# A change to a kernel

A Trainium2 kernel in raw Bass. Each change is traced through the code before it is run; then its result is given, and at the end why.

## The inputs

The reference program's inputs, by name, type and shape:

~~~text
L0_attn_x: float32 [4, 256, 256]
L0_attn_norm1_w: float32 [256]
L0_attn_left_W: float32 [256, 256]
L0_attn_left_b: float32 [256]
L0_attn_right_W: float32 [256, 256]
L0_attn_right_b: float32 [256]
L0_attn_conv_w: float32 [4, 256]
L0_attn_conv_b: float32 [256]
L0_attn_ga_W: float32 [256, 256]
L0_attn_ga_b: float32 [256]
L0_attn_gx_W: float32 [256, 256]
L0_attn_gx_b: float32 [256]
L0_attn_a_param: float32 [256]
L0_attn_out_W: float32 [256, 256]
L0_attn_out_b: float32 [256]
L0_attn_norm2_w: float32 [256]
L0_attn_up1_W: float32 [256, 768]
L0_attn_up1_b: float32 [768]
L0_attn_up2_W: float32 [256, 768]
L0_attn_up2_b: float32 [768]
L0_attn_down_W: float32 [768, 256]
L0_attn_down_b: float32 [256]
L0_ffn_gate_w: float32 [256, 8]
L0_ffn_w1: float32 [8, 256, 1024]
L0_ffn_b1: float32 [8, 1024]
L0_ffn_w2: float32 [8, 1024, 256]
L0_ffn_b2: float32 [8, 256]
L0_c: float32 [4, 256]
L0_wmod: float32 [256, 1536]
~~~

## The kernel

This version passes the check below. Parts that the changes do not touch are left out, as marked.

~~~python
from contextlib import ExitStack
import concourse.bass as bass
from concourse import mybir
ALU = mybir.AluOpType
ACT = mybir.ActivationFunctionType
F32 = mybir.dt.float32
F32R = mybir.dt.float32r
I32 = mybir.dt.int32
BF16 = mybir.dt.bfloat16
# ... lines 10 to 15 stand in the diff
    def take(self, key, drains=1, bank=None):
        b = self.next if bank is None else bank
        self.next = (b + 1) % 8
        self.filled[b] += 1
        self.at[key] = (b, self.filled[b], self.drained[b])
        self.drained[b] += drains
    def loop(self, key, bank):
        self.at[key] = (bank, self.filled[bank], self.drained[bank])
class Steps:
    def __init__(self, engine, sem):
        self.engine, self.sem, self.n = engine, sem, 0
    def mark(self, ins):
        ins.then_inc(self.sem, 1)
        self.n += 1
        return self.n
    def need(self, n):
        self.engine.wait_ge(self.sem, n)
    def link(self, ins):
        self.need(self.mark(ins))
def adaln_block(nc, I, out):
    B, S, D = I["L0_attn_x"].shape
    H = I["L0_attn_left_W"].shape[1]
    F = I["L0_attn_up1_W"].shape[1]
    _, E = I["L0_ffn_gate_w"].shape
    FE = I["L0_ffn_w1"].shape[2]
    T = B * S
    NH = T // HT
    TT = T // P
    TH = HT // P
    BH = HT // S
    KD, KH, KF, KE = D // P, H // P, F // P, FE // P
    TAPS = I["L0_attn_conv_w"].shape[0]
    PAD = TAPS - 1
# ... lines 49 to 57 left out
    order = Order()
    for key in ["cT", "mod_a", ("xh", 0, 0), ("xh", 0, 1), ("ms", 0), "vec", ("rb", 0), ("xh", 1, 0), ("xh", 1, 1)]:
        order.take(key, drains=2 if key[0] in ("xh", "rb") else 1)
# ... lines 61 to 77 left out
    for key in ["mod_b", "gb", "b1"]:
# ... lines 79 to 81 left out
    order.take(("busy", 6), drains=0)
    order.take(("ms2", 0))
    order.take(("busy", 4), drains=0)
    order.take(("rb2", 0), drains=2)
    order.take(("busy", 5), drains=0)
    order.take("gate_sums")
    def take_up(hf, m):
        order.take(("up1", hf, m))
# ... lines 90 to 96 stand in the diff
    def take_xh2(hf):
        for dt in range(KD):
            order.take(("xh2", hf, dt), drains=2)
    def take_biases(hf):
        for p in range(2):
            order.take(("b2", hf, p))
    def take_h2t(hf):
        for p in range(2):
            order.take(("h2t", hf, p))
# ... lines 106 to 113 left out
    order.take(("rb2", 1), drains=2)
    take_up(0, 4)
    for dt in range(KD):
        order.take(("xr", 1, dt))
    take_up(0, 5)
# ... lines 119 to 150 stand in the diff
    ctx = ExitStack()
    with ctx:
        sem = lambda n: ctx.enter_context(nc.semaphore(n))
        bank = [ctx.enter_context(nc.psum_tensor(f"bank{b}", [P, HT], F32)) for b in range(8)]
        filled = [sem(f"bank_filled{b}") for b in range(8)]
        drained = [sem(f"bank_drained{b}") for b in range(8)]
        SA, CA, GA, SB, CB, GB = range(6)
        top = [(nc.sbuf_base + 31) // 32 * 32]
        def at(name, off, shape, dt=F32):
            return nc.alloc_sbuf_tensor_at(name, [P, *shape], dt, offset=off)
# ... lines 161 to 164 left out
        def new(name, shape, dt=F32):
            n = 4
            for s in shape:
                n *= s
            return at(name, region(n), shape, dt)
        ident = new("ident", [P])
# ... lines 171 to 177 left out
        small = new("small", [64])
        c_row = new("c_row", [D])
        cT = new("cT", [KD, B])
        gate_w = new("gate_w", [KD, E])
        b2_row = new("b2_row", [D])
        stat = new("stat", [TT, 6])
        mv = new("mv", [TT, 2])
        std = new("std", [TT])
# ... lines 186 to 192 stand in the diff
        overflow = new("overflow", [1], I32)
        slot_a, slot_b = new("slot_a", [TT], I32), new("slot_b", [TT], I32)
        EXTRA = E + 2
        DX = D + EXTRA
        blank = new("blank", [(CAP + P - 1) // P, EXTRA])
# ... lines 198 to 200 left out
        gate_by_batch, shift_by_batch = [rt[:, n].rearrange("p t e -> p (t e)").rearrange("p (k b e) -> p k b e", k=KD, b=B) for n in (4, 8)]
        gate_sums = new("gate_sums", [2, B, E])
        centred = new("centred", [TH])
        o_xT = top[0]
        xT = new("xT", [KD, T])
        hT = new("hT", [KD, T])
# ... lines 207 to 225 left out
        TB = KD * T * 4
# ... lines 227 to 231 left out
        v_hi, v_lo = at("v_hi", o_r1, [KF, T], F32R), at("v_lo", o_r1 + 3 * TB, [KF, T], F32R)
        HB = HT * 4
        o_t = region(12 * HB)
        tmp = at("tmp", o_t, [12, HT])
        g_tile = [tmp[:, k, :] for k in (0, 1, 8, 9)]
        v_tile = [tmp[:, 4, :], tmp[:, 5, :], v_more[:, 0, :], v_more[:, 1, :]]
# ... lines 238 to 240 left out
        xhat = at("xhat", o_t + 6 * HB, [TT, D])
        o_rbuf = region(max(4 * BH * (S + PAD), TT * DX) * 4)
        rbuf = at("rbuf", o_rbuf, [4, BH, S + PAD])
        e_raw1 = at("e_raw1", o_raw, [EPACK])
        e_raw2 = at("e_raw2", o_raw + EB, [EPACK])
# ... lines 246 to 252 stand in the diff
        g_hi = at("g_hi", o_r1, [KE, T], F32R)
        g_lo = at("g_lo", o_r1 + KE * T * 4, [KE, T], F32R)
        g_raw = at("g_raw", o_r1 + 2 * KE * T * 4, [4, HT])
        acc = at("acc", o_xT, [TT, D])
        assert 2 * KE * T * 4 + 4 * HB <= 2 * KF * T * 4 + 12 * HB
        w1_hi, w1_lo, w2_hi, w2_lo = [], [], [], []
# ... lines 259 to 287 left out
        def C(name, k=0):
            return cols[:, row[name] + k:row[name] + k + 1]
        def M(which, dt, b):
            return mod[:, 2 * which + dt, b:b + 1]
# ... lines 292 to 296 left out
        x_in = [sem(f"x_in{h}") for h in range(NH)]
        vec_in, c_in, ffn_in = sem("vec_in"), sem("c_in"), sem("ffn_in")
        wmod_in, wmod2_in, wmod3_in, vec2_in = sem("wmod_in"), sem("wmod2_in"), sem("wmod3_in"), sem("vec2_in")
        a_in = [sem(f"a_in_{n}") for n, _ in first]
# ... lines 301 to 306 left out
        mv_done, std_done, xhat_done = sem("mv_done"), sem("std_done"), sem("xhat_done")
        square_done, rinv_done = sem("square_done"), sem("rinv_done")
        n_hi_done, n_lo_done = sem("n_hi_done"), sem("n_lo_done")
        conv_done = sem("conv_done")
# ... lines 311 to 317 stand in the diff
        overflow_done, slots_done = sem("overflow_done"), sem("slots_done")
        rest_done = sem("rest_done")
        marks_done, blank_done, blank_in = sem("marks_done"), sem("blank_done"), sem("blank_in")
        table_in, base_in, spare_in = sem("table_in"), sem("base_in"), sem("spare_in")
        meta_in, gb_in = [sem(f"meta_in{e}") for e in range(E)], [sem(f"gb_in{s}") for s in range(2)]
        rows_filled = sem("rows_filled")
        a_scattered, b_scattered = [sem(f"a_scattered{h}") for h in range(NH)], [sem(f"b_scattered{h}") for h in range(NH)]
        xe_in = [sem(f"xe_in{s}") for s in range(2)]
        xe_hi_done, xe_lo_done = sem("xe_hi_done"), sem("xe_lo_done")
        own_hi_done, own_lo_done = sem("own_hi_done"), sem("own_lo_done")
        y_added = [sem(f"y_added{s}") for s in range(2)]
# ... lines 329 to 335 left out
        dve_step, pool_step = sem("dve_step"), sem("pool_step")
        acc_done = sem("acc_done")
# ... lines 338 to 344 stand in the diff
        gb_table = nc.dram_tensor("gb_table", (B, D), F32, kind="Internal").ap()
        def overflowed(engine):
            engine.wait_ge(overflow_done, 1)
            return engine.value_load(overflow[0:1, 0:1], min_val=0, max_val=1)
# ... lines 349 to 355 left out
        def _(sp):
# ... lines 357 to 394 left out
            sp.dma_start(gb_table, c_row[0:B, :]).then_inc(table_in, 16)
            sp.wait_ge(table_in, 16)
            sp.dma_start(gbb[:].rearrange("p b d -> p (b d)"),
                         gb_table.rearrange("(o b) d -> o (b d)", o=1).to_broadcast([P, B * D])).then_inc(gbb_in, 16)
# ... lines 399 to 401 left out
            with sp.If(ov == 0):
                def rows_of(buf, e, room):
                    r = buf[e * room:e * room + CAP]
                    return r[0:whole].rearrange("(k p) d -> p k d", p=P), r[whole:CAP].rearrange("(c o) d -> c o d", o=1)
                def load_x(e):
                    a, b = rows_of(x_rows[:, 0:D], e, T)
                    sp.dma_start(xe_tok[e % 2][:, 0:ST - 1, :], a).then_inc(xe_in[e % 2], 16)
                    sp.dma_start(xe_tok[e % 2][0:LAST, ST - 1:ST, :], b).then_inc(xe_in[e % 2], 16)
                    a, b = rows_of(x_rows[:, D:DX], e, T)
                    sp.dma_start(meta[:, e, 0:ST - 1, :], a).then_inc(meta_in[e], 16)
                    sp.dma_start(meta[0:LAST, e, ST - 1:ST, :], b).then_inc(meta_in[e], 16)
                for hf in range(NH):
                    sp.wait_ge(a_scattered[hf], 16 * TH)
                load_x(0)
                for hf in range(NH):
                    sp.wait_ge(b_scattered[hf], 16 * TH)
                load_x(1)
                sp.wait_ge(rest_done, TT // 2)
                sp.dma_start(out_view, x2_tok[:]).then_inc(base_in, 16)
                b5, turned, _ = order.at[("rest", 1)]
# ... lines 422 to 429 left out
                        load_w2(e + 2)
                for s in range(2):
                    sp.wait_ge(y_added[s], 16 * ST * (E // 2))
            with sp.Else():
                for hf in range(NH):
                    sp.wait_ge(a_scattered[hf], 16 * TH)
                    sp.wait_ge(b_scattered[hf], 16 * TH)
                sp.wait_ge(w1_hi_done, 2)
                sp.wait_ge(w2_hi_done, 1)
                load_w1(0)
# ... lines 440 to 450 left out
                sp.wait_ge(stored, 16 * NH)
        @block.tensor
        def _(pe):
            def begin(key):
                b, _, need = order.at[key]
                if need:
                    pe.wait_ge(drained[b], need)
                return b, bank[b]
            def end(ins, b):
                ins.then_inc(filled[b], 1)
            def until_drained(key, times=1):
                b, _, before_ = order.at[key]
                pe.wait_ge(drained[b], before_ + times)
# ... lines 464 to 535 left out
            def stay_busy(key, w, n):
                b, ps = begin(key)
                for k in range(n):
                    ins = nc.tensor.matmul(ps[:], w[:, 0:P], w[:, 0:HT], start=True, stop=True)
                end(ins, b)
# ... lines 541 to 591 left out
            def up(hf, m):
                pe.wait_ge(n_hi_done, KD * (hf + 1))
                pe.wait_ge(n_lo_done, KD * (hf + 1))
                product(("up1", hf, m), wm(0, KD)(m), split_of(n_hi, n_lo, hf), KD)
                product(("up2", hf, m), wm(1, KD)(m), split_of(n_hi, n_lo, hf), KD)
            def down(hf, dts=range(KD)):
                wm_ready(3)
                for dt in dts:
                    w, v = wm(2, KF)(dt), split_of(v_hi, v_lo, hf)
                    b, ps = begin(("down", hf, dt))
                    for c in range(KF):
                        pe.wait_ge(v_hi_done, KF * hf + c + 1)
                        pe.wait_ge(v_lo_done, KF * hf + c + 1)
# ... lines 605 to 607 left out
            def to_tokens(key, hf, src):
                for p in range(2):
                    b, ps = begin((key, hf, p))
                    for q in range(2):
                        for dt in range(KD):
                            t = hf * TH + 2 * p + q
# ... lines 614 to 634 stand in the diff
                    transposes(("xh2", hf, dt), lambda j: xhat2[:, j, dt * P:(dt + 1) * P], TH, P)
            def h2_to_tokens(hf):
                for dt in range(KD):
                    until_drained(("xh2", hf, dt), 2)
                to_tokens("h2t", hf, hT)
            def places(hf):
                pe.wait_ge(consts2_done, 3)
                pe.wait_ge(sel_done, hf + 1)
                sel = sel_16
                b, ps = begin(("places", hf))
                t0 = hf * TH
                nc.tensor.matmul(ps[:, 0:TH * E], earlier[:], sel[:, t0:t0 + TH, :].rearrange("p t e -> p (t e)"), start=True, stop=False)
                nc.tensor.matmul(ps[:, TH * E:(TH + 1) * E], all_ones[:], sel[:, t0 + TH - 1, :], start=False, stop=False)
                for t in range(t0 + TH - 1):
                    a = max(t + 1 - t0, 0)
                    n = TH + 1 - a
                    ins = nc.tensor.matmul(ps[:, a * E:(a + n) * E].rearrange("p (t e) -> p t e", e=E), all_ones[:],
                                           sel[:, t:t + 1, :].to_broadcast([P, n, E]), start=False, stop=(t == t0 + TH - 2))
                end(ins, b)
            def turn_weights(hf):
                pe.wait_ge(top_done, 3 * hf + 3)
                b, ps = begin(("cwT", hf))
                for j in range(TH):
                    ins = nc.tensor.transpose(ps[0:E, j * P:(j + 1) * P], rt[:, 5, hf * TH + j, :], ident[:])
                end(ins, b)
# ... lines 660 to 675 left out
            up(0, 4)
            x_blocks("xr", 1, x_tok)
            up(0, 5)
# ... lines 679 to 708 stand in the diff
                with pe.Fori(0, E) as e:
                    pe.wait_ge(e1_hi_done, e + 1)
                    pe.wait_ge(e1_lo_done, e + 1)
                    for n in range(NH * KE):
                        hf, f = n // KE, n % KE
                        b, _, need = order.at[("s1", n % 4)]
                        pe.wait_ge(drained[b], e * (NH * KE // 4) + need + n // 4)
# ... lines 716 to 721 left out
                    for t8 in range(TT):
# ... lines 723 to 726 left out
                        b, _, need = order.at[("rest", t8 % 4)]
# ... lines 728 to 790 left out
        def _(act):
            def full(key):
                b, n, _ = order.at[key]
                act.wait_ge(filled[b], n)
                return b, bank[b]
            def until_drained(key, times=1):
                b, _, before_ = order.at[key]
                act.wait_ge(drained[b], before_ + times)
# ... lines 799 to 809 left out
            def ln_root(n):
                hf = (n - 1) % NH
                act.wait_ge(mv_done, n)
                nc.scalar.activation(std[:, hf * TH:(hf + 1) * TH], mv[:, hf * TH:(hf + 1) * TH, 1], ACT.Sqrt,
                                     bias=eps_ln).then_inc(std_done, 1)
# ... lines 815 to 889 left out
            act.wait_ge(y_done, KH)
# ... lines 891 to 911 stand in the diff
                for dt in range(KD):
                    b, ps = full(("xh2", hf, dt))
                    for q in range(BH):
# ... lines 915 to 931 stand in the diff
                nc.scalar.activation(rt[:, 1, ts, :], rt[:, 0, ts, :], ACT.Exp).then_inc(exp_done, 1)
            def keep_weights(hf):
                b, ps = full(("cwT", hf))
                nc.scalar.activation(cwT[0:E, hs[hf]], ps[0:E, :], ACT.Copy).then_inc(drained[b], 1)
# ... lines 936 to 940 left out
            def w1_hi_of(e):
                act.wait_ge(raw1_in, (e + 1) * 16)
                nc.scalar.activation(w1_hi[e % 2][:], e_raw1[:].rearrange("p (k n) -> p k n", k=KD), ACT.Copy).then_inc(w1_hi_done, 1)
# ... lines 944 to 950 stand in the diff
                if n == 2:
# ... lines 952 to 955 left out
                if n == 4:
                    hi_of_n(1, ("rb2", 1))
# ... lines 958 to 978 stand in the diff
            keep_biases(1)
# ... lines 980 to 986 stand in the diff
                        nc.scalar.activation(n_hi[:, dt, hs[hf]], hT[:, dt, hs[hf]], ACT.Copy).then_inc(h2_hi, 1)
                act.wait_ge(rest_done, TT // 2)
                with act.Fori(0, E) as e:
# ... lines 990 to 993 left out
                    for n in range(NH * KE):
                        hf, f = n // KE, n % KE
                        b, base, before_ = order.at[("s1", n % 4)]
                        act.wait_ge(filled[b], e * (NH * KE // 4) + base + n // 4 + 1)
                        act.wait_ge(g_free, e * NH * KE + n + 1)
                        nc.scalar.activation(g_raw[:, n % 4, :], bank[b][:], ACT.Gelu,
                                             bias=b1_now[:, f:f + 1]).then_inc(drained[b], 1)
# ... lines 1001 to 1005 left out
            def x_hi(e):
                for dt in range(KD):
                    b, base, _ = order.at[("rest", dt)]
                    act.wait_ge(filled[b], e + base + 1)
                    nc.scalar.activation(xe_hi[e % 2][:, dt, :], bank[b][:, 0:CAP], ACT.Copy).then_inc(xe_hi_done, 1)
            def own_gelu(e, f):
                b, base, _ = order.at[("s1", f % 4)]
# ... lines 1013 to 1050 left out
        def _(dve):
            st = Steps(dve, dve_step)
            def full(key):
                b, n, _ = order.at[key]
                dve.wait_ge(filled[b], n)
                return b, bank[b]
            def until_drained(key, times=1):
                b, _, before_ = order.at[key]
                dve.wait_ge(drained[b], before_ + times)
# ... lines 1060 to 1067 left out
            def ln_stats(tile):
                for j, src in tile:
                    last = nc.vector.bn_stats(stat[:, j, :], src)
                st.link(last)
                for j, _ in tile:
                    last = nc.vector.bn_aggr(mv[:, j, :], stat[:, j, :])
                last.then_inc(mv_done, 1)
# ... lines 1075 to 1237 left out
            dve.sem_inc(gb_bounded, 1)
            def v_of(n):
                hf, m = n // KF, n % KF
                until_drained(("up1", hf, m))
                b, ps = full(("up2", hf, m))
                if n >= 4:
# ... lines 1244 to 1261 stand in the diff
                    b, ps = full(("x2t", hf, p))
                    tiles += [(hf * TH + 2 * p + q, ps[:, q * D:(q + 1) * D]) for q in range(2)]
                return tiles
            def second_norm(hf):
                tiles = x2_tiles(hf)
                ln_apply(tiles, xhat2, hf + 3, [order.at[("x2t", hf, p)][0] for p in range(2)], first=hf * TH)
                until_drained(("x2t", hf, 0))
                until_drained(("x2t", hf, 1))
                dve.sem_inc(xhat_done, 1)
            def token_logits(hf):
# ... lines 1272 to 1283 left out
                if hf:
                    inverse(hf)
                    nc.vector.scalar_tensor_tensor(out=centred[:], in0=mv[:, ts, 0], scalar=-1.0, in1=rstd[:, ts],
                                                   op0=ALU.mult, op1=ALU.mult).then_inc(centred_done, 1)
# ... lines 1288 to 1296 left out
            def choose(hf):
                ts = slice(hf * TH, (hf + 1) * TH)
                pe_ = rt[:, 0, ts, :]
                mine = pe_.rearrange("p t (e o) -> p t e o", o=1).to_broadcast([P, TH, E, E])
# ... lines 1301 to 1312 stand in the diff
                nc.vector.tensor_scalar(sel_16[:, ts, :], rank, 2.0, None, ALU.is_lt).then_inc(sel_done, 1)
                st.link(nc.vector.tensor_scalar(sel, rank, 2.0, None, ALU.is_lt))
            def centre(hf):
                ts = slice(hf * TH, (hf + 1) * TH)
                st.link(nc.vector.tensor_reduce(big[:, ts], rt[:, 0, ts, :], mybir.AxisListType.X, ALU.max))
                nc.vector.tensor_tensor(rt[:, 0, ts, :], rt[:, 0, ts, :], across(big[:, ts]), ALU.subtract).then_inc(top_done, 1)
            def weights(hf):
                ts = slice(hf * TH, (hf + 1) * TH)
                dve.wait_ge(exp_done, hf + 1)
                st.link(nc.vector.tensor_tensor(rt[:, 3, ts, :], rt[:, 6, ts, :], rt[:, 1, ts, :], ALU.mult))
                st.link(nc.vector.tensor_reduce(big[:, ts], rt[:, 3, ts, :], mybir.AxisListType.X, ALU.add))
                st.link(nc.vector.reciprocal(big[:, ts], big[:, ts]))
                nc.vector.tensor_tensor(h2_rows[:, ts, D:D + E], rt[:, 3, ts, :], across(big[:, ts]), ALU.mult).then_inc(top_done, 1)
                nc.vector.tensor_tensor(rt[:, 5, ts, :], rt[:, 3, ts, :], across(big[:, ts]), ALU.mult).then_inc(top_done, 1)
# ... lines 1327 to 1346 stand in the diff
                                        ALU.subtract).then_inc(w1_lo_done, 1)
            def w2_lo_of(e):
# ... lines 1349 to 1354 stand in the diff
                    b, ps = full("gate_sums")
                    nc.vector.tensor_copy(gate_sums[:], ps[:, 0:2 * B * E].rearrange("p (g b e) -> p g b e", g=2, b=B)).then_inc(drained[b], 1)
# ... lines 1357 to 1360 left out
                if n == 3:
                    rms_apply(("rb2", 1), 1, ("out", 1), "norm2_w")
# ... lines 1363 to 1394 stand in the diff
                for k in range(2):
# ... lines 1396 to 1402 stand in the diff
                    bits = biases[:, 2 * p:2 * p + 2, :]
                    st.link(nc.vector.tensor_tensor(bits, bits, h2_rows[:, 2 * p:2 * p + 2, 0:D], ALU.add))
                    st.link(nc.vector.tensor_tensor(bits, bits, g, ALU.mult))
                    nc.vector.tensor_tensor(x2_tok[:, 2 * p:2 * p + 2, :], x2_tok[:, 2 * p:2 * p + 2, :], bits, ALU.add).then_inc(rest_done, 1)
            dve.wait_ge(rest_done, TT // 2)
            at_branch = st.n
            ov = overflowed(dve)
            with dve.If(ov == 0):
                def x_lo(e):
                    for dt in range(KD):
                        b, base, _ = order.at[("rest", dt)]
                        dve.wait_ge(xe_hi_done, e * KD + dt + 1)
                        nc.vector.tensor_tensor(xe_lo[e % 2][:, dt, :], bank[b][:, 0:CAP], xe_hi[e % 2][:, dt, :].bitcast(F32), ALU.subtract).then_inc(xe_lo_done, 1)
# ... lines 1416 to 1419 left out
                def keep_y(e, k):
                    n = P if k < ST - 1 else LAST
                    b, base, _ = order.at[("rest", 2 + k % 2)]
# ... lines 1423 to 1453 left out
            with dve.Else():
# ... lines 1455 to 1460 left out
                with dve.Fori(0, E) as e:
# ... lines 1462 to 1467 left out
                    for t8 in range(TT):
                        b, base, before_ = order.at[("rest", t8 % 4)]
# ... lines 1470 to 1474 left out
                        dve.sem_inc(acc_turn, 1)
                for t in range(TT):
                    st.link(nc.vector.tensor_tensor(acc[:, t, :], acc[:, t, :], gbb[:, t * P // S, :], ALU.mult))
                    nc.vector.tensor_tensor(acc[:, t, :], acc[:, t, :], x2_tok[:, t, :], ALU.add).then_inc(acc_done, 1)
        @block.gpsimd
        def _(pool):
            hs = [slice(h * HT, (h + 1) * HT) for h in range(NH)]
            load_vectors(pool, names[1::2], vec2_in)
            nc.gpsimd.memset(ident[:], 0.0).then_inc(ident_done, 1)
            pool.wait_ge(ident_done, 1)
            nc.gpsimd.affine_select(out=ident[:], in_=ident[:], compare_op=ALU.not_equal, fill=1.0, base=0,
                                    pattern=[[-1, P]], channel_multiplier=1).then_inc(ident_done, 1)
            nc.gpsimd.memset(all_ones[:], 1.0).then_inc(consts2_done, 1)
            nc.gpsimd.memset(earlier[:], 1.0).then_inc(consts2_done, 1)
# ... lines 1489 to 1497 stand in the diff
            nc.gpsimd.iota(blank[:].bitcast(I32)[:, :, E:E + 1], [[P, ST], [1, 1]], base=T, channel_multiplier=1).then_inc(blank_done, 1)
            def until_drained(key, times=1):
                b, _, before_ = order.at[key]
                pool.wait_ge(drained[b], before_ + times)
            def lo(dst, whole, hi, done):
                nc.gpsimd.tensor_tensor(dst, whole, hi.bitcast(F32), ALU.subtract).then_inc(done, 1)
            pool.wait_ge(conv_done, NH * KH)
# ... lines 1505 to 1511 stand in the diff
            def scatter(t, slots_, done):
                nc.gpsimd.indirect_dma_start(x_rows, bass.IndirectOffsetOnAxis(ap=slots_[:, t:t + 1], axis=0), h2_rows[:, t, :], None).then_inc(done, 16)
            def to_experts(hf):
                for p in range(2):
                    until_drained(("h2t", hf, p))
                pool.wait_ge(top_done, 3 * hf + 2)
                pool.wait_ge(slots_done, 2 * hf + 1)
                for j in range(TH):
                    scatter(hf * TH + j, slot_a, a_scattered[hf])
                pool.wait_ge(slots_done, 2 * hf + 2)
                for j in range(TH):
                    scatter(hf * TH + j, slot_b, b_scattered[hf])
            pool.wait_ge(rows_filled, 16)
# ... lines 1525 to 1531 left out
            with pool.If(ov == 0):
                spans = [(k, P if k < ST - 1 else LAST) for k in range(ST)]
                ids = meta[:].bitcast(I32)
                def gather_gb(e):
                    pool.wait_ge(meta_in[e], 32)
                    if e >= 2:
                        for j, per in ((2, 2), (3, 1)):
                            b, _, before_ = order.at[("rest", j)]
# ... lines 1540 to 1543 left out
                def add_y(e):
                    if e >= 1:
                        pool.wait_ge(y_added[(e - 1) % 2], 16 * ST * ((e - 1) // 2 + 1))
                    for k, n in spans:
                        b, _, before_ = order.at[("rest", 2 + k % 2)]
                        pool.wait_ge(drained[b], before_ + e * (1 if k % 2 else 2) + k // 2 + 1)
                        nc.gpsimd.indirect_dma_start(out_rows, bass.IndirectOffsetOnAxis(ap=ids[0:n, e, k, E:E + 1], axis=0),
                                                     y_tok[e % 2][0:n, k, :], None, compute_op=ALU.add).then_inc(y_added[e % 2], 16)
# ... lines 1552 to 1554 left out
                for e in range(E):
                    add_y(e)
# ... lines 1557 to 1563 stand in the diff
                    lo(e1_lo[:], e_raw1[:].rearrange("p (k n) -> p k n", k=KD), e1_hi[:], e1_lo_done)
# ... lines 1565 to 1581 left out
~~~

## The check

Each version is built for the chip and then run in the instruction-level simulator with its race detector on. The run must end, and the outputs must be finite and agree with the reference within bounds. A version can fail by a data race, a semaphore race, a deadlock, NaN or inf, wrong values, a read of memory that it has not written, or a refusal by the build. The simulator fills memory that was never written with NaN and refuses most reads of bytes that still belong to an earlier tile. The race detector takes semaphore waits and drains, with what follows from them, as order. Queue order serves between TensorE's matmuls and transposes, except in the row-tile case below; on another engine it does not order a compute instruction's write after an earlier compute instruction's read, whatever the distance. It also counts as data races, when nothing orders them, two engines on one PSUM bank and 32-partition quadrant, reads included; two matmuls from different row tiles of one tiling mode into one bank and quadrant; and two Pool instructions in which different Q7 cores both read or both write the same 16 partitions, the cores being counted from each operand's start partition. A wait on an engine's compute instruction covers its earlier compute instructions. Most reads of SBUF or PSUM bytes last written under another tensor's name are refused, padding included.

## Change 1, to the kernel above

~~~diff
--- before.py
+++ after.py
@@ -10,6 +10,8 @@
 P = 128
 HT = 512
 CAP = 320
+TIE = 2.0 ** -120
+BELOW_TIE = TIE * (1 - 2.0 ** -24)
 class Order:
     def __init__(self):
         self.filled, self.drained, self.at, self.next = [0] * 8, [0] * 8, {}, 0
@@ -90,7 +92,7 @@
         order.take(("up2", hf, m))
     def take_down(hf):
         for dt in range(KD):
-            order.take(("down", hf, dt))
+            order.take(("down", hf, dt), drains=2)
     def take_x2t(hf):
         for p in range(2):
             order.take(("x2t", hf, p), drains=2)
@@ -119,32 +121,38 @@
     take_up(1, 0)
     take_down(0)
     take_up(1, 1)
-    take_up(1, 2)
     take_x2t(0)
     order.take(("logits", 0))
+    take_up(1, 2)
     take_up(1, 3)
+    take_xh2(0)
     take_up(1, 4)
+    take_h2t(0)
     take_up(1, 5)
-    take_xh2(0)
-    order.take(("down", 1, 0))
-    take_h2t(0)
     order.take(("places", 0))
-    order.take(("down", 1, 1))
-    take_x2t(1)
-    order.take(("logits", 1))
+    take_down(1)
     order.take(("cwT", 0))
-    order.take(("busy", 1), drains=0, bank=6)
-    order.take(("xh2", 1, 0), drains=2, bank=6)
-    order.take(("xh2", 1, 1), drains=2)
-    order.take(("places", 1))
-    order.take(("busy", 3), drains=0, bank=4)
-    order.next = 1
-    order.take(("h2t", 1, 0))
-    order.take(("h2t", 1, 1), bank=4)
-    take_biases(0)
-    order.take(("cwT", 1))
-    take_biases(1)
-    order.take(("busy", 2), drains=0)
+    first_bank = order.next
+    def take_at(key, n, drains=1):
+        order.take(key, drains=drains, bank=(first_bank + n) % 8)
+    for p in range(2):
+        order.take(("x2t", 1, p))
+    take_at(("logits", 1), 2)
+    take_at(("busy", 1), 3, 0)
+    take_at(("xh2", 1, 0), 3, KD)
+    take_at(("places", 1), 4)
+    take_at(("xh2", 1, 1), 5, KD)
+    take_at(("busy", 3), 6, 0)
+    take_at(("h2t", 1, 0), 6)
+    take_at(("busy", 7), 7, 0)
+    take_at(("h2t", 1, 1), 7)
+    take_at(("b2", 0, 0), 2)
+    take_at(("b2", 0, 1), 4)
+    take_at(("cwT", 1), 3)
+    take_at(("b2", 1, 0), 5)
+    take_at(("b2", 1, 1), 2)
+    for n in range(TH + 1):
+        take_at(("paced", n), 4, 0)
     for j in range(4):
         order.loop(("s1", j), j)
         order.loop(("rest", j), 4 + j)
@@ -186,7 +194,7 @@
         rstd = new("rstd", [TT])
         rms = new("rms", [2, TH])
         rinv = new("rinv", [2, TH])
-        before = new("before", [E, E])
+        margin = new("margin", [E, E])
         earlier, all_ones = new("earlier", [P], BF16), new("all_ones", [P], BF16)
         sel_16 = new("sel_16", [TT, E], BF16)
         slot_base = new("slot_base", [E])
@@ -246,7 +254,7 @@
         assert 4 * EB <= 6 * NM * 4 and 2 * EB <= 3 * NM * 4
         e1_hi, e1_lo = at("e1_hi", o_wm, [KD, FE], F32R), at("e1_lo", o_wm + EB, [KD, FE], F32R)
         e2_hi, e2_lo = at("e2_hi", o_wm + 2 * EB, [KE, D], F32R), at("e2_lo", o_wm + 3 * EB, [KE, D], F32R)
-        rank_tmp = at("rank_tmp", o_t + 8 * HB, [2 * TH * E * E])
+        rank_tmp = at("rank_tmp", o_t + 6 * HB, [TH * E * E])
         cwT = at("cwT", o_r1 + 3 * TB, [T])
         xhat2 = at("xhat2", o_t + 10 * HB, [TH, D])
         biases = at("biases", o_r1, [TT, D])
@@ -311,7 +319,7 @@
         lru_out, root_out = sem("lru_out"), sem("root_out")
         y_done = sem("y_done")
         v_hi_done, v_lo_done = sem("v_hi_done"), sem("v_lo_done")
-        x2_done = sem("x2_done")
+        norm2_done = sem("norm2_done")
         h2_hi, h2_lo = sem("h2_hi"), sem("h2_lo")
         top_done, exp_done = sem("top_done"), sem("exp_done")
         consts2_done, sel_done = sem("consts2_done"), sem("sel_done")
@@ -338,7 +346,7 @@
         g_free, acc_turn = sem("g_free"), sem("acc_turn")
         gelu_ready, gates_scaled, centred_done = sem("gelu_ready"), sem("gates_scaled"), sem("centred_done")
         bias_done, gb_bounded, gbb_in = sem("bias_done"), sem("gb_bounded"), sem("gbb_in")
-        abs_done, x2_half = sem("abs_done"), sem("x2_half")
+        abs_done = sem("abs_done")
         def three(m, n):
             return ((m[0], n[0]), (m[0], n[1]), (m[1], n[0]))
         x_rows = nc.dram_tensor("x_rows", (E * T, DX), F32, kind="Internal").ap()
@@ -614,21 +622,38 @@
                             ins = nc.tensor.transpose(ps[:, q * D + dt * P:q * D + (dt + 1) * P], src[:, dt, t * P:(t + 1) * P], ident[:])
                     end(ins, b)
             def x2_and_logits(hf, dt):
-                pe.wait_ge(x2_done, KD * hf + dt + 1)
-                for p in range(2):
-                    b, ps = begin(("x2t", hf, p)) if dt == 0 else (order.at[("x2t", hf, p)][0], bank[order.at[("x2t", hf, p)][0]])
+                def bank_of(key):
+                    return begin(key) if dt == 0 else (order.at[key][0], bank[order.at[key][0]])
+                lb, logits = bank_of(("logits", hf))
+                for p in range(BH):
+                    until_drained(("down", hf, dt), p + 1)
+                    b, ps = bank_of(("x2t", hf, p))
                     for q in range(2):
                         t = hf * TH + 2 * p + q
                         ins = nc.tensor.transpose(ps[:, q * D + dt * P:q * D + (dt + 1) * P], xT[:, dt, t * P:(t + 1) * P], ident[:])
                     if dt == KD - 1:
                         end(ins, b)
-                b, ps = begin(("logits", hf)) if dt == 0 else (order.at[("logits", hf)][0], bank[order.at[("logits", hf)][0]])
                 for j in range(TH):
                     t = hf * TH + j
-                    ins = nc.tensor.matmul(ps[:, j * E:(j + 1) * E], xT[:, dt, t * P:(t + 1) * P], gate_by_batch[:, dt, t * P // S, :],
+                    ins = nc.tensor.matmul(logits[:, j * E:(j + 1) * E], xT[:, dt, t * P:(t + 1) * P], gate_by_batch[:, dt, t * P // S, :],
                                            start=(dt == 0 and j == 0), stop=(dt == KD - 1 and j == TH - 1))
                 if dt == KD - 1:
-                    end(ins, b)
+                    end(ins, lb)
+            def xhat2_rows(q):
+                b, ps = begin(("xh2", 1, q))
+                for j in range(2):
+                    pe.wait_ge(norm2_done, 2 * q + j + 1)
+                    for dt in range(KD):
+                        ins = nc.tensor.transpose(ps[:, dt * S + j * P:dt * S + (j + 1) * P], xhat2[:, 2 * q + j, dt * P:(dt + 1) * P], ident[:])
+                end(ins, b)
+            def h2_rows_of(q):
+                until_drained(("xh2", 1, q), KD)
+                b, ps = begin(("h2t", 1, q))
+                for j in range(2):
+                    for dt in range(KD):
+                        t = TH + 2 * q + j
+                        ins = nc.tensor.transpose(ps[:, j * D + dt * P:j * D + (dt + 1) * P], hT[:, dt, t * P:(t + 1) * P], ident[:])
+                end(ins, b)
             def xhat2_blocks(hf):
                 pe.wait_ge(xhat_done, hf + 3)
                 for dt in range(KD):
@@ -679,30 +704,37 @@
             up(1, 0)
             down(0)
             up(1, 1)
-            up(1, 2)
             for dt in range(KD):
                 x2_and_logits(0, dt)
+            up(1, 2)
             up(1, 3)
+            xhat2_blocks(0)
             up(1, 4)
+            h2_to_tokens(0)
             up(1, 5)
-            xhat2_blocks(0)
+            places(0)
             down(1, [0])
-            h2_to_tokens(0)
-            places(0)
             down(1, [1])
+            turn_weights(0)
             x2_and_logits(1, 0)
-            turn_weights(0)
             x2_and_logits(1, 1)
             pe.wait_ge(w1_hi_done, 1)
-            stay_busy(("busy", 1), w1_hi[0].rearrange("p k n -> p (k n)"), 11)
-            xhat2_blocks(1)
+            any_w1 = w1_hi[0].rearrange("p k n -> p (k n)")
+            stay_busy(("busy", 1), any_w1, 8)
+            xhat2_rows(0)
             places(1)
-            stay_busy(("busy", 3), w1_hi[0].rearrange("p k n -> p (k n)"), 4)
-            h2_to_tokens(1)
+            xhat2_rows(1)
+            stay_busy(("busy", 3), any_w1, 3)
+            h2_rows_of(0)
+            stay_busy(("busy", 7), any_w1, 4)
+            h2_rows_of(1)
             second_biases(0)
             turn_weights(1)
             second_biases(1)
-            stay_busy(("busy", 2), w1_hi[0].rearrange("p k n -> p (k n)"), 30)
+            for n in range(TH):
+                pe.wait_ge(a_scattered[1], 16 * (n + 1))
+                stay_busy(("paced", n), any_w1, 4)
+            stay_busy(("paced", TH), any_w1, 7)
             def all_experts():
                 pe.wait_ge(h2_hi, NH * KD)
                 pe.wait_ge(h2_lo, NH * KD)
@@ -891,21 +923,22 @@
             def v_hi_of(n):
                 until_drained(("up2", n // KF, n % KF))
                 nc.scalar.activation(v_hi[:, n % KF, hs[n // KF]], v_tile[n % 4], ACT.Copy).then_inc(v_hi_done, 1)
-            def up_gelu(n):
+            def up_gelu(n, last=True):
                 b, ps = full(("up1", n // KF, n % KF))
                 if n >= 4:
                     until_drained(("up2", (n - 4) // KF, (n - 4) % KF))
                 nc.scalar.activation(g_tile[n % 4], ps[:], ACT.Gelu, bias=C("up1_b", n % KF)).then_inc(drained[b], 1)
-                if n >= 1:
+                if n >= 1 and last:
                     v_hi_of(n - 1)
             def keep_x2(hf):
                 for p in range(2):
-                    until_drained(("x2t", hf, p))
+                    if hf == 0:
+                        until_drained(("x2t", hf, p))
                     b, ps = full(("x2t", hf, p))
                     nc.scalar.activation(x2_tok[:, hf * TH + 2 * p:hf * TH + 2 * p + 2, :], ps[:].rearrange("p (q d) -> p q d", q=2),
                                          ACT.Copy).then_inc(drained[b], 1)
-            def keep_h2(hf):
-                for p in range(2):
+            def keep_h2(hf, ps_=range(2)):
+                for p in ps_:
                     b, ps = full(("h2t", hf, p))
                     nc.scalar.activation(h2_rows[:, hf * TH + 2 * p:hf * TH + 2 * p + 2, 0:D], ps[:].rearrange("p (q d) -> p q d", q=2), ACT.Copy).then_inc(drained[b], 1)
             def modulate2(hf):
@@ -915,17 +948,17 @@
                         bb = hf * BH + q
                         nc.scalar.activation(hT[:, dt, bb * S:(bb + 1) * S], ps[:, q * S:(q + 1) * S], ACT.Identity,
                                              scale=M(CB, dt, bb), bias=M(SB, dt, bb)).then_inc(drained[b], 1)
+            def modulate_last():
+                b, ps = full(("xh2", 1, 1))
+                for dt in range(KD):
+                    nc.scalar.activation(hT[:, dt, T - S:T], ps[:, dt * S:(dt + 1) * S], ACT.Identity,
+                                         scale=M(CB, dt, B - 1), bias=M(SB, dt, B - 1)).then_inc(drained[b], 1)
             def norm2(hf):
                 act.wait_ge(centred_done, 1)
                 for j in range(TH):
                     b, ps = full(("x2t", hf, j // 2))
-                    ins = nc.scalar.activation(xhat2[:, j, :], ps[:, j % 2 * D:(j % 2 + 1) * D], ACT.Identity,
-                                               scale=rstd[:, hf * TH + j:hf * TH + j + 1], bias=centred[:, j:j + 1])
-                    if j % 2:
-                        ins.then_inc(drained[b], 1)
-                for p in range(2):
-                    until_drained(("x2t", hf, p))
-                act.sem_inc(xhat_done, 1)
+                    nc.scalar.activation(xhat2[:, j, :], ps[:, j % 2 * D:(j % 2 + 1) * D], ACT.Identity,
+                                         scale=rstd[:, hf * TH + j:hf * TH + j + 1], bias=centred[:, j:j + 1]).then_inc(norm2_done, 1)
             def numerators(hf):
                 ts = slice(hf * TH, (hf + 1) * TH)
                 act.wait_ge(top_done, 3 * hf + 1)
@@ -944,7 +977,7 @@
             def w2_hi_of(e):
                 act.wait_ge(raw2_in, (e + 1) * 16)
                 nc.scalar.activation(w2_hi[e % 2][:], e_raw2[:].rearrange("p (k n) -> p k n", k=KE), ACT.Copy).then_inc(w2_hi_done, 1)
-            for n in range(NH * KF):
+            for n in range(NH * KF - 1):
                 up_gelu(n)
                 if n == 1:
                     squares(1, "out", 1)
@@ -958,21 +991,25 @@
                     keep_x(1)
                 if n == KF:
                     w1_hi_of(0)
+                if n == KF + 1:
+                    ln_root(3)
+                if n == KF + 2:
+                    keep_x2(0)
                 if n == KF + 3:
-                    ln_root(3)
-                if n == KF + 4:
-                    keep_x2(0)
+                    modulate2(0)
+            keep_h2(0)
+            v_hi_of(NH * KF - 2)
+            numerators(0)
+            up_gelu(NH * KF - 1, False)
             v_hi_of(NH * KF - 1)
-            modulate2(0)
-            keep_h2(0)
             w2_hi_of(0)
-            numerators(0)
             keep_weights(0)
             ln_root(4)
             norm2(1)
-            modulate2(1)
             numerators(1)
-            keep_h2(1)
+            keep_h2(1, [0])
+            modulate_last()
+            keep_h2(1, [1])
             keep_x2(1)
             keep_biases(0)
             keep_weights(1)
@@ -980,7 +1017,7 @@
             w1_hi_of(1)
             nc.scalar.activation(centred[:], centred[:], ACT.Gelu).then_inc(gelu_ready, 1)
             def all_experts():
-                b, n, _ = order.at[("busy", 2)]
+                b, n, _ = order.at[("paced", TH)]
                 act.wait_ge(filled[b], n)
                 for hf in range(NH):
                     for dt in range(KD):
@@ -1244,18 +1281,25 @@
                     dve.wait_ge(v_lo_done, n - 3)
                 nc.vector.scalar_tensor_tensor(out=v_tile[n % 4], in0=ps[:], scalar=C("up2_b", m), in1=g_tile[n % 4],
                                                op0=ALU.add, op1=ALU.mult).then_inc(drained[b], 1)
+            def rest_of_x2(hf):
+                for dt in range(KD):
+                    until_drained(("xr", hf, dt))
+                    for q in range(BH):
+                        bb = hf * BH + q
+                        cs = slice(bb * S, (bb + 1) * S)
+                        st.mark(nc.vector.tensor_scalar(tmp[:, 2 + dt, q * S:(q + 1) * S], hT[:, dt, cs], C("down_b", dt), M(GA, dt, bb), ALU.add, ALU.mult))
+                    st.need(st.n)
+                    st.mark(nc.vector.tensor_tensor(xT[:, dt, hs[hf]], xT[:, dt, hs[hf]], tmp[:, 2 + dt, :], ALU.add))
+                return st.n
             def x2_of(hf, dts=range(KD)):
+                st.need(rest_ready[hf])
                 for dt in dts:
                     b, ps = full(("down", hf, dt))
-                    nc.vector.scalar_tensor_tensor(out=tmp[:, 2 + dt, :], in0=ps[:], scalar=C("down_b", dt), in1=hT[:, dt, hs[hf]],
-                                                   op0=ALU.add, op1=ALU.add).then_inc(drained[b], 1)
-                    until_drained(("down", hf, dt))
                     for q in range(BH):
                         bb = hf * BH + q
                         xs = xT[:, dt, bb * S:(bb + 1) * S]
-                        ins = nc.vector.scalar_tensor_tensor(out=xs, in0=tmp[:, 2 + dt, q * S:(q + 1) * S], scalar=M(GA, dt, bb), in1=xs,
-                                                             op0=ALU.mult, op1=ALU.add)
-                        ins.then_inc(x2_done if q else x2_half, 1)
+                        nc.vector.scalar_tensor_tensor(out=xs, in0=ps[:, q * S:(q + 1) * S], scalar=M(GA, dt, bb), in1=xs,
+                                                       op0=ALU.mult, op1=ALU.add).then_inc(drained[b], 1)
             def x2_tiles(hf):
                 tiles = []
                 for p in range(2):
@@ -1301,12 +1345,9 @@
                 other = pe_.rearrange("p t (o e) -> p t o e", o=1).to_broadcast([P, TH, E, E])
                 half = TH * E * E
                 beats = rank_tmp[:, 0:half].rearrange("p (t e o) -> p t e o", t=TH, e=E)
-                ties = rank_tmp[:, half:2 * half].rearrange("p (t e o) -> p t e o", t=TH, e=E)
-                st.mark(nc.vector.tensor_tensor(beats, other, mine, ALU.is_gt))
-                st.link(nc.vector.tensor_tensor(ties, other, mine, ALU.is_equal))
+                st.link(nc.vector.tensor_tensor(beats, other, mine, ALU.subtract))
                 dve.wait_ge(ident_done, 3)
-                st.link(nc.vector.tensor_tensor(ties, ties, before[:].rearrange("p (t e) o -> p t e o", t=1).to_broadcast([P, TH, E, E]), ALU.mult))
-                st.link(nc.vector.tensor_tensor(beats, beats, ties, ALU.add))
+                st.link(nc.vector.tensor_tensor(beats, beats, margin[:].rearrange("p (t e) o -> p t e o", t=1).to_broadcast([P, TH, E, E]), ALU.is_gt))
                 rank = rt[:, 2, ts, :]
                 st.link(nc.vector.tensor_reduce(rank, beats, mybir.AxisListType.X, ALU.add))
                 sel = rt[:, 6, ts, :]
@@ -1327,20 +1368,22 @@
             def slots(hf):
                 ts = slice(hf * TH, (hf + 1) * TH)
                 b, ps = full(("places", hf))
-                if hf == NH - 1:
-                    most = small[:, 32:33]
-                    st.link(nc.vector.tensor_reduce(most, ps[:, TH * E:(TH + 1) * E], mybir.AxisListType.X, ALU.max))
-                    nc.vector.tensor_scalar(overflow[:], most, float(CAP), None, ALU.is_gt).then_inc(overflow_done, 1)
                 slot, sel = rt[:, 7, ts, :], rt[:, 6, ts, :]
                 st.need(slot_base_ready)
                 nc.vector.tensor_tensor(slot, ps[:, 0:TH * E].rearrange("p (t e) -> p t e", e=E),
                                         slot_base[:].rearrange("p (t e) -> p t e", t=1).to_broadcast([P, TH, E]), ALU.add).then_inc(drained[b], 1)
+                if hf == NH - 1:
+                    most = small[:, 32:33]
+                    full_up = st.mark(nc.vector.tensor_reduce(most, ps[:, TH * E:(TH + 1) * E], mybir.AxisListType.X, ALU.max))
                 until_drained(("places", hf))
                 st.link(nc.vector.tensor_tensor(slot, slot, sel, ALU.mult))
                 st.mark(nc.vector.tensor_reduce(high[:, ts], slot, mybir.AxisListType.X, ALU.max))
                 st.link(nc.vector.tensor_reduce(both[:, ts], slot, mybir.AxisListType.X, ALU.add))
                 nc.vector.scalar_tensor_tensor(out=slot_a[:, ts], in0=both[:, ts], scalar=-1.0, in1=high[:, ts], op0=ALU.add, op1=ALU.subtract).then_inc(slots_done, 1)
                 nc.vector.tensor_scalar(slot_b[:, ts], high[:, ts], -1.0, None, ALU.add).then_inc(slots_done, 1)
+                if hf == NH - 1:
+                    st.need(full_up)
+                    nc.vector.tensor_scalar(overflow[:], most, float(CAP), None, ALU.is_gt).then_inc(overflow_done, 1)
             def w1_lo_of(e):
                 dve.wait_ge(w1_hi_done, e + 1)
                 nc.vector.tensor_tensor(w1_lo[e % 2][:], e_raw1[:].rearrange("p (k n) -> p k n", k=KD), w1_hi[e % 2][:].bitcast(F32),
@@ -1349,6 +1392,7 @@
                 dve.wait_ge(w2_hi_done, e + 1)
                 nc.vector.tensor_tensor(w2_lo[e % 2][:], e_raw2[:].rearrange("p (k n) -> p k n", k=KE), w2_hi[e % 2][:].bitcast(F32),
                                         ALU.subtract).then_inc(w2_lo_done, 1)
+            rest_ready = {}
             for n in range(KF + 1):
                 v_of(n)
                 if n == 0:
@@ -1363,32 +1407,37 @@
                     m_lo(2)
                 if n == 4:
                     rms_lo(("rb2", 1), 1, 2)
-            until_drained(("xr", 0, 0))
-            until_drained(("xr", 0, 1))
-            x2_of(0)
+                if n == 5:
+                    rest_ready[0] = rest_of_x2(0)
+            x2_of(0, [0])
+            rest_ready[1] = rest_of_x2(1)
+            x2_of(0, [1])
             v_of(KF + 1)
             until_drained("gate_sums")
             w1_lo_of(0)
+            ln_stats(x2_tiles(0))
+            second_norm(0)
             v_of(KF + 2)
-            ln_stats(x2_tiles(0))
+            token_logits(0)
             v_of(KF + 3)
-            second_norm(0)
-            token_logits(0)
-            v_of(KF + 4)
-            v_of(KF + 5)
-            until_drained(("up2", 1, KF - 1))
             choose(0)
             centre(0)
-            until_drained(("xr", 1, 0))
-            until_drained(("xr", 1, 1))
+            v_of(KF + 4)
+            weights(0)
+            slots(0)
+            v_of(KF + 5)
+            dve.wait_ge(v_lo_done, NH * KF - 1)
+            dve.wait_ge(v_hi_done, NH * KF)
+            nc.vector.tensor_tensor(v_lo[:, KF - 1, hs[1]], v_tile[(NH * KF - 1) % 4], v_hi[:, KF - 1, hs[1]].bitcast(F32), ALU.subtract).then_inc(v_lo_done, 1)
             x2_of(1, [0])
-            slots(0)
-            weights(0)
             x2_of(1, [1])
             ln_stats(x2_tiles(1))
             token_logits(1)
             choose(1)
             centre(1)
+            b, ps = full(("xh2", 1, 0))
+            for dt in range(KD):
+                nc.vector.tensor_scalar(hT[:, dt, BH * S:(BH + 1) * S], ps[:, dt * S:(dt + 1) * S], M(CB, dt, BH), M(SB, dt, BH), ALU.mult, ALU.add).then_inc(drained[b], 1)
             slots(1)
             weights(1)
             for hf in range(NH):
@@ -1396,7 +1445,7 @@
                     p = 2 * hf + k
                     until_drained(("b2", hf, k))
                     until_drained(("h2t", hf, k))
-                    until_drained(("x2t", hf, 1), 2)
+                    until_drained(("x2t", hf, 1), 1 if hf else 2)
                     if p == 0:
                         dve.wait_ge(gbb_in, 16)
                     g = gbb[:, 2 * p * P // S:2 * p * P // S + 1, :].to_broadcast([P, 2, D])
@@ -1489,9 +1538,9 @@
             pool.wait_ge(consts2_done, 2)
             nc.gpsimd.affine_select(out=earlier[:], in_=earlier[:], compare_op=ALU.is_gt, fill=0.0, base=0,
                                     pattern=[[1, P]], channel_multiplier=-1).then_inc(consts2_done, 1)
-            nc.gpsimd.memset(before[:], 1.0).then_inc(pool_step, 1)
+            nc.gpsimd.memset(margin[:], -TIE).then_inc(pool_step, 1)
             pool.wait_ge(pool_step, 1)
-            nc.gpsimd.affine_select(out=before[:], in_=before[:], compare_op=ALU.is_gt, fill=0.0, base=0,
+            nc.gpsimd.affine_select(out=margin[:], in_=margin[:], compare_op=ALU.is_gt, fill=BELOW_TIE, base=0,
                                     pattern=[[1, E], [-1, E]], channel_multiplier=0).then_inc(ident_done, 1)
             nc.gpsimd.memset(blank[:], 0.0).then_inc(blank_done, 1)
             pool.wait_ge(blank_done, 1)
@@ -1505,7 +1554,7 @@
             marks = h2_rows[:].bitcast(I32)
             nc.gpsimd.iota(marks[:, :, D + E:D + E + 1], [[P, TT], [1, 1]], base=0, channel_multiplier=1).then_inc(marks_done, 1)
             nc.gpsimd.iota(marks[:, :, D + E + 1:DX], [[1, TT // (S // P)], [0, S // P]], base=0, channel_multiplier=0).then_inc(marks_done, 1)
-            for n in range(NH * KF):
+            for n in range(NH * KF - 1):
                 hf, m = n // KF, n % KF
                 pool.wait_ge(v_hi_done, n + 1)
                 lo(v_lo[:, m, hs[hf]], v_tile[n % 4], v_hi[:, m, hs[hf]], v_lo_done)
@@ -1557,7 +1606,7 @@
                     if e + 2 < E:
                         gather_gb(e + 2)
             with pool.Else():
-                b, n, _ = order.at[("busy", 2)]
+                b, n, _ = order.at[("paced", TH)]
                 pool.wait_ge(filled[b], n)
                 with pool.Fori(0, E) as e:
                     pool.wait_ge(e1_hi_done, e + 1)
~~~

### Trace

1. Hunks in order.
 - Constants TIE and BELOW_TIE are added.
 - `down` takes `drains=2`.
 - Half 1's bank plan is rewritten through `take_at`. x2t(1) falls to one drain, and the `paced` keys replace `busy 2`.
 - `before` becomes `margin`. `rank_tmp` is halved and moved from o_t+8HB to o_t+6HB.
 - `x2_done`, `x2_half` go; `norm2_done` comes.
 - PE: x2_and_logits is rewritten, xhat2_rows and h2_rows_of are new, the order changes and paced waits on `a_scattered[1]` are added.
 - ACT: the loop runs to 11, modulate_last is new, norm2 signals per tile.
 - DVE: rest_of_x2, choose, slots, the last v_lo and half 1's first hT block.
 - Pool: margin, 11 v_lo passes, `paced` as gate.

2. Bank plan. The printed shapes give KD=2, KF=6, TH=4, BH=2. Number banks from up1(1,0) as 0.
 - up(1,0): 0,1. down(0): 2,3. up(1,1): 4,5. x2t(0): 6,7. logits0: 0.
 - up(1,2): 1,2. up(1,3): 3,4. xh2(0): 5,6. up(1,4): 7,0. h2t(0): 1,2.
 - up(1,5): 3,4. places0: 5. down(1): 6,7. cwT0: 0. So first_bank=1.
 - x2t(1): 1,2. logits1: 3. busy1 and xh2(1,0): 4. places1: 5. xh2(1,1): 6. busy3 and h2t(1,0): 7. busy7 and h2t(1,1): 0.
 - b2(0,0): 3. b2(0,1): 5. cwT1: 4. b2(1,0): 6. b2(1,1): 3. paced: 5.
 
 PE issues in this order on every bank, so the `filled` and `drained` counts line up.

3. Is there a cycle among PE, ACT and DVE?
 - DVE's v_of(7) needs nothing of ACT later than up_gelu(7). ACT's ln_root(3) after n=7 needs ln_stats(0), which follows v_of(7).
 - keep_x2(0) after n=8 needs second_norm(0), which precedes v_of(8).
 - up2(1,4) needs logits0 drained by token_logits(0), which precedes v_of(9).
 - v_hi_of(10) needs v_of(10), after centre(0). Then numerators(0) gives exp_done 1, which weights(0) awaits.
 - up_gelu(11) precedes v_of(11). No cycle appears.

4. Do the v_lo counts agree? Pool makes 11 increments. DVE waits `v_lo_done, NH * KF - 1` = 11 and v_hi_done 12, then adds the twelfth. PE's last wait is 12. v_tile[11 % 4] is slot 3, which v_of(11) filled. The two engines' increments are ordered by the wait at 11.

5. rest_of_x2. tmp 2 and 3 receive (hT + down_b)·GA, `st.need(st.n)` follows, then xT adds them. x2_of begins with `st.need(rest_ready[hf])`, so the xT read-after-write is held by a semaphore, one of the cures that the Trainium skill's VectorE page gives for it on one engine. The second call, between x2_of(0,[0]) and x2_of(0,[1]), finds the first call's tmp reads already awaited. The value is the same sum as before. The lines that fill hT and define keep_x are left out.

6. down's two drains. q=0 and q=1 each increment; PE's `until_drained(("down", hf, dt), p + 1)` precedes tiles 2p and 2p+1, which are exactly block p of S=256. The logits matmuls come after both. They close.

7. Tie rule. For other < mine the bound is -TIE; otherwise it is TIE·(1-2^-24), the fp32 neighbour below TIE. So d > BELOW_TIE means d >= TIE, and the reverse pair asks -d > -TIE, or d < TIE. Exactly one wins, and self loses. rank_tmp no longer covers tmp[8], which is g_tile[2], still live when choose(0) runs between v_of(9) and v_of(10). Other users of tmp[6] and tmp[7] at that time are left out.

8. Half 1's norm. norm2_done counts 1 to 4, and xhat2_rows(q) waits 2q+1 and 2q+2. Bank layout dt*S + j*P matches the readers' dt*S slices. xh2(1,0) gets two DVE drains and xh2(1,1) two ACT drains, against KD=2 taken. No remaining visible wait asks for xhat_done 4. x2t(1) is read by DVE statistics and then by ACT after centred_done, so those reads do not meet.

9. slots(1), the moved reduction. Formerly `st.link(nc.vector.tensor_reduce(most, ps[:, TH * E:...` stood before the instruction carrying `.then_inc(drained[b], 1)`. Now the tensor_tensor into `slot` carries that increment, and `full_up = st.mark(nc.vector.tensor_reduce(most, ps[:, TH * E:(TH + 1) * E], ...))` comes afterwards, still reading bank 5. Who waits on that drain? Bank 5's next taker after places(1) is b2(0,1): `take_at(("places", 1), 4)` and `take_at(("b2", 0, 1), 4)`. places took one drain, so begin(("b2",0,1)) passes once the tensor_tensor completes.

10. Does another wait on PE's way order the reduction before b2(0,1)? After places(1) PE waits on:
 - norm2_done 3 and 4 (ACT);
 - bank 6, drained by x2_of(1,[0]), and bank 7, by x2_of(1,[1]);
 - xh2(1,0), drained by DVE before slots(1);
 - bank 0, cwT0, by ACT;
 - xh2(1,1), by modulate_last. ACT's path there needs numerators(1), hence top_done 4 from centre(1), before slots(1);
 - bank 3, logits1, by token_logits(1).

 The first visible PE wait that covers a DVE instruction after the reduction is turn_weights(1)'s top_done 6, and it comes after second_biases(0). The reduction's own increment goes to dve_step, which only DVE's Steps uses in the printed lines. The body of second_biases is left out; half 0's inputs give no visible reason for it to wait on slots(1).

11. So DVE's read of bank 5 and PE's matmul write of b2(0,1) are unordered. The 3 busy matmuls and 4 more put time between them, but time is not order. The Trainium skill's PSUM page says to guard by bank and quadrant, not by address, because the hardware does not arbitrate, so the reduction's small column range does not help.

12. The paced waits: `pe.wait_ge(a_scattered[1], 16 * (n + 1))` at 16, 32, 48 and 64, while four scatters share one semaphore in flight. The Trainium skill's DMA page says such an intermediate count can be made of several DMAs' partial completions. Nothing is read on its strength, yet different increments can meet the wait at 16. This is a second suspicion, of the semaphore kind; it lies later on PE than b2(0,1), and whether the detector objects within one Pool queue is not shown.

13. Remaining places. cwT half 0 overlays v_lo's m=0, hf 0 columns, last read by down(0); the PE fill of cwT0 follows that. w2_hi_of(0) moves ahead of the norm work, and its address lines are left out. The last v_lo subtraction on DVE has the form w1_lo already uses there. overflow now waits on full_up, so its scalar input is ready.

14. Weighing. The bank-5 drain now announces a bank whose later reader is still to run, and the next matmul group there is admitted by that drain alone. This holds on every schedule as far as printed waits show, and it is met before the paced waits. The forecast is a data race between DVE's reduction and PE's b2(0,1), with a semaphore race at the paced waits as the runner-up.

Verdict before the run: it fails with a data race (chance of passing: 14 in 100).

### Result

The version failed with a data race.

~~~text
PsumBankConflict: PSUM bank conflict (core 0): PE WRITE(bank7) and the earlier DVE READ(bank7) both use PSUM bank 7, partitions 0-31, and nothing orders them: the earlier instruction is DVE instruction #243 and engine PE is only synchronized with DVE instructions through #242.
Prior Instruction I-3853 : DVE TensorReduce out=[dt.float32@small_57_set+32:[[64, 128], [1, 1]]] in=[dt.float32@bank7_set+32:[[512, 128], [1, 8]]] op=AluOpType.max axis=AxisListType.X  update:S[dve_step]++1
Current Instruction I-1018 :  PE Matmult wait:S[bank_drained7]>=13 out=[dt.float32@bank7_set:[[512, 128], [1, 256]]] in=[dt.float32@b2_row_61_set:[[256, 8], [1, 256]], dt.float32@cwT_115_set+256:[[1024, 8], [1, 128]]] start_tensor_calc=True stop_tensor_calc=True tile_size=(32, 128) tile_position=(0, 0) 
~~~

## Trying a fix

Steps 9 to 11 found it. Their bank 5 is the message's bank7: DVE #243 is the `most` reduction, #242 the `slot` tensor_tensor, and b2(0,1) waits only for bank_drained7 >= 13. The repair must put both reads behind that drain.

~~~diff
--- before.py
+++ after.py
@@ -1371,9 +1371,9 @@
                 slot, sel = rt[:, 7, ts, :], rt[:, 6, ts, :]
                 st.need(slot_base_ready)
-                nc.vector.tensor_tensor(slot, ps[:, 0:TH * E].rearrange("p (t e) -> p t e", e=E),
-                                        slot_base[:].rearrange("p (t e) -> p t e", t=1).to_broadcast([P, TH, E]), ALU.add).then_inc(drained[b], 1)
                 if hf == NH - 1:
                     most = small[:, 32:33]
                     full_up = st.mark(nc.vector.tensor_reduce(most, ps[:, TH * E:(TH + 1) * E], mybir.AxisListType.X, ALU.max))
+                nc.vector.tensor_tensor(slot, ps[:, 0:TH * E].rearrange("p (t e) -> p t e", e=E),
+                                        slot_base[:].rearrange("p (t e) -> p t e", t=1).to_broadcast([P, TH, E]), ALU.add).then_inc(drained[b], 1)
                 until_drained(("places", hf))
                 st.link(nc.vector.tensor_tensor(slot, slot, sel, ALU.mult))
~~~

A wait on the tensor_tensor's drain covers earlier DVE instructions, so the reduction placed before it is covered too. Neither the drain count nor the dve_step count changes, and the overflow test stays late behind `st.need(full_up)`. No new wait arises, so no new deadlock. The remaining risk is older: the paced waits at 16, 32 and 48 on a_scattered[1] may show as a semaphore race that this fault hid. Chance of passing: 80 in 100.

The patched version failed with a semaphore race.

~~~text
SemaphoreRace: PE (I-1034) waits for semaphore $183 a_scattered1 >= 16, which can be met by Pool (I-4605) (incremented it to 16) and also by Pool (I-4614) (incremented it to 64): on hardware the wait may pass after either.
~~~

### A second try, on top of the first

The bank conflict is gone; the fault that step 12 suspected now shows. PE's first paced wait asks for a_scattered1 >= 16. `to_experts(1)` issues four slot_a scatters with no wait between them, and each adds 16 to that one semaphore. The message's Pool I-4605 brings it to 16 and I-4614 to 64. The fourth scatter's increments are ordered neither after PE's wait nor after the first scatter's increments, so shares of several scatters can make up 16; 32 and 48 have the same defect. The changed line is PE's `pe.wait_ge(a_scattered[1], 16 * (n + 1))`; SP waits only for the full 64. Each scatter but the last must land before the next is issued. One Pool wait gives that order and keeps PE's pacing, while separate semaphores would also change SP's waits.

~~~diff
--- before.py
+++ after.py
@@ -1568,4 +1568,6 @@
                 for j in range(TH):
                     scatter(hf * TH + j, slot_a, a_scattered[hf])
+                    if hf == NH - 1 and j < TH - 1:
+                        pool.wait_ge(a_scattered[hf], 16 * (j + 1))
                 pool.wait_ge(slots_done, 2 * hf + 2)
                 for j in range(TH):
~~~

Pool issues scatter 2 only after the count reaches 16, and so on, so every later increment follows those that PE's wait counted. Pool waits only for scatters it has already issued, so no cycle arises, and all totals stay the same. The price is that half 1's slot_a scatters no longer overlap. A third, hidden fault or an unexpected use of a_scattered in left-out lines remains possible, but nothing printed points to one. Chance of passing: 87 in 100.

The patched version passed the check.

The check passes. The first run lost the bank conflict, and the second lost the semaphore race; the patched version was not run on a chip. The first patch cures its fault. The second cures the race but adds more order than needed: the first three `slot_a` scatters of half 1 must each land before the next is issued, so their overlap goes. "Each scatter but the last must land" holds only for one shared semaphore; with one for each, none has to.

## Why change 1 failed

PSUM: two engines on one bank and quadrant need an order, which the check demands. Before the change, `st.link` on the reduction stood ahead of the addition that carries the drain, so the drain followed both reads. A chip is exposed too: the Trainium skill's PSUM page says the hardware does not arbitrate, and an overlap raises `PSUM_COLLISION` with wrong data for the read, here the count behind `overflow`. Whether the two overlap in time on a chip is not run.

Semaphore: an increment that a wait did not count is safe when ordered after the wait or after the increments it counted. Before the change no printed line waited for part of a half's scatters; SP asked for `16 * TH`. The change adds PE's waits for 16, 32 and 48. No printed line reads scattered data on the strength of those three, so on a chip an early pass would, as far as is printed, shift only PE's pacing.

The trace in hindsight. Steps 9 to 11 decided the first fault; bank 5 there is relative numbering.

Step 13 is false: "w2_hi_of(0) moves ahead of the norm work". It already stood before `ln_root(4)` and `norm2(1)`; the change moves it from before `numerators(0)` to after it.

Step 10 left the body of `second_biases` open; the first message settles that nothing there orders the reduction. Steps 5, 7 and 13 leave other points on left-out lines.

Step 12's second suspicion was right, and its open question is answered: with the bank conflict gone, the detector objected to the wait for 16 on `a_scattered[1]` although all the scatters go out from Pool. The patched version keeps the paced waits and orders each of these scatters' increments after those of the scatter before it.

To carry over. When a PSUM read is moved past the instruction that carries the bank's drain increment, check that the bank's next writer still waits for that read; a mark on the reader's own step semaphore does not hold another engine. When a wait asks for part of the count that several DMAs in flight add to one semaphore, order the increments that it does not count after the wait or after the increments that it counts, or give each DMA its own semaphore.
